# A change to a kernel

A Trainium2 kernel in Tile for eight cores. Each change is traced through the code before it is run; then its result is given, and at the end why.

## The inputs

From the reference program:

~~~python
kernel_name = 'mk_flamingo_gated_d1_seqx_r8_1472a2'
~~~

The reference program's inputs, by name, type and shape, before any split over the cores:

~~~text
x: bfloat16 [4, 256, 256]
ctx_2048: bfloat16 [4, 1601, 256]
g_xattn: bfloat16 [1]
g_ffn: bfloat16 [1]
L0_xattn_Wq: bfloat16 [256, 256]
L0_xattn_bq: bfloat16 [256]
L0_xattn_Wkv: bfloat16 [256, 512]
L0_xattn_bkv: bfloat16 [512]
L0_xattn_Wp: bfloat16 [256, 256]
L0_xattn_bp: bfloat16 [256]
L0_ffn_router_w: bfloat16 [64, 256]
L0_ffn_gate_up_proj: bfloat16 [64, 128, 256]
L0_ffn_down_proj: bfloat16 [64, 256, 64]
L0_ffn_shared_gate_w: bfloat16 [64, 256]
L0_ffn_shared_up_w: bfloat16 [64, 256]
L0_ffn_shared_down_w: bfloat16 [256, 64]
L0_ffn_shared_expert_gate_w: bfloat16 [1, 256]
~~~

## The kernel

This version passes the check below. Parts that the changes do not touch are left out, as marked.

~~~python
import math
import concourse.bass as bass
import concourse.tile as tile
from concourse import mybir
f32 = mybir.dt.float32
bf16 = mybir.dt.bfloat16
f16 = mybir.dt.float16
ALU = mybir.AluOpType
ACT = mybir.ActivationFunctionType
AX = mybir.AxisListType
PSUM = bass.MemoryType.PSUM
RG = [list(range(8))]
NCH = 51
QB = 256
NQB = 4
MAGIC = 12582912.0
LN255 = math.log(255.0)
PAD = -30000.0
LEAD = 15
BETA = 0.3
FILL = 0.7
DENSITY = 0.45
WIN = 1.7
AXES = ("core_a", "core_b", "hbm")
def input_shard_spec():
    return {
        "L0_ffn_gate_up_proj": (AXES, None, None),
        "L0_ffn_down_proj": (AXES, None, None),
    }
def kernel(tc, ins, outs):
    nc = tc.nc
    ET = mybir.EngineType
    from contextlib import ExitStack
    with ExitStack() as es:
        cp = es.enter_context(tc.tile_pool(name="const", bufs=1))
        wk = es.enter_context(tc.tile_pool(name="work", bufs=2))
        pp = es.enter_context(tc.tile_pool(name="ps", bufs=1, space=PSUM))
        with tc.manual_schedule(engines={ET.PE, ET.Activation, ET.DVE, ET.Pool}):
            body(tc, nc, ins, outs, cp, wk, pp, es)
def body(tc, nc, ins, outs, cp, wk, pp, es):
    from contextlib import ExitStack
    pro = ExitStack()
    pr = pro.enter_context(tc.tile_pool(name="pro", bufs=1))
# ... lines 44 to 47 left out
    def ps2(shape=(128, 1024), dt=f32):
        return pp.tile(list(shape), dt, tag="mx", name="mx", bufs=2)
    def ps1(shape=(128, 512), dt=f32):
        return pp.tile(list(shape), dt, tag="st", name="st", bufs=3)
    def psa(shape=(128, 512), dt=f32):
        return pp.tile(list(shape), dt, tag="acc", name="acc", bufs=1)
    pid = nc.sync.partition_id()
    wqkv = pr.tile([128, 2, 768], bf16, name="wqkv")
    nc.scalar.dma_start(out=wqkv[:, :, 256:768], in_=ins["L0_xattn_Wkv"][:, :].rearrange("(k p) n -> p k n", p=128))
    bkv = pr.tile([128, 512], bf16, name="bkv")
# ... lines 58 to 60 left out
    bqb = pr.tile([128, 256], bf16, name="bqb")
    nc.scalar.dma_start(out=bqb[:], in_=ins["L0_xattn_bq"][:].unsqueeze(0).to_broadcast([128, 256]))
    xt = pr.tile([128, 256], bf16, name="xt")
    nc.sync.dma_start(out=xt[:], in_=x[bass.ds(pid * 128, 128), :])
    cxl = pr.tile([128, 7, 256], bf16, tag="c35", name="cxl", bufs=2)
# ... lines 66 to 69 left out
    gts = cp.tile([128, 2, 1], bf16, name="gts")
    nc.sync.dma_start(out=gts[:, 0, :], in_=ins["g_xattn"][:].unsqueeze(0).to_broadcast([128, 1]))
    nc.sync.dma_start(out=gts[:, 1, :], in_=ins["g_ffn"][:].unsqueeze(0).to_broadcast([128, 1]))
    gun = pr.tile([128, 8, 256], bf16, name="gun")
    nc.sync.dma_start(out=gun[:], in_=ins["L0_ffn_gate_up_proj"][:, :, :].rearrange("e n f -> n e f"))
    dn = pr.tile([128, 2, 8, 64], bf16, name="dn")
    for k in range(2):
        nc.sync.dma_start(out=dn[:, k], in_=ins["L0_ffn_down_proj"][:, k * 128:(k + 1) * 128, :].rearrange("e p i -> p e i"))
    wp = cp.tile([32, 8, 256], bf16, name="wp")
    nc.sync.dma_start(out=wp[:], in_=ins["L0_xattn_Wp"][:, :].rearrange("(r p) f -> p r f", p=32))
    bp = cp.tile([1, 256], bf16, name="bp")
    nc.sync.dma_start(out=bp[:], in_=ins["L0_xattn_bp"][:].unsqueeze(0))
    rwn = cp.tile([65, 256], bf16, name="rwn")
    nc.sync.dma_start(out=rwn[0:64, :], in_=ins["L0_ffn_router_w"][:, :])
    nc.sync.dma_start(out=rwn[64:65, :], in_=ins["L0_ffn_shared_expert_gate_w"][:, :])
    sgun = cp.tile([128, 256], bf16, name="sgun")
    nc.sync.dma_start(out=sgun[0:64, :], in_=ins["L0_ffn_shared_gate_w"][:, :])
    nc.sync.dma_start(out=sgun[64:128, :], in_=ins["L0_ffn_shared_up_w"][:, :])
    sdn = cp.tile([128, 2, 64], bf16, name="sdn")
    nc.sync.dma_start(out=sdn[:], in_=ins["L0_ffn_shared_down_w"][:, :].rearrange("(k p) i -> p k i", p=128))
    xm = cp.tile([128, NQB, 256], bf16, name="xm")
# ... lines 91 to 93 left out
    identf = cp.tile([128, 128], f32, name="identf")
    nc.gpsimd.memset(identf[:], 1.0)
    nc.gpsimd.affine_select(out=identf[:], in_=identf[:], compare_op=ALU.is_equal, fill=0.0, base=0, pattern=[[-1, 128]], channel_multiplier=1)
    identb = cp.tile([128, 128], bf16, name="identb")
    nc.gpsimd.tensor_copy(identb[:], identf[:])
    identh = cp.tile([128, 128], f16, name="identh")
    nc.gpsimd.tensor_copy(identh[:], identf[:])
    onesb = cp.tile([128, 128], bf16, name="onesb")
    nc.gpsimd.memset(onesb[:], 1.0)
    zerob = cp.tile([128, 256], bf16, name="zerob")
    nc.gpsimd.memset(zerob[:], 0.0)
    chalf = cp.tile([128, 1], f32, name="chalf")
    nc.gpsimd.memset(chalf[:], -0.5)
    cmagic = cp.tile([128, 1], f32, name="cmagic")
    nc.gpsimd.memset(cmagic[:], MAGIC)
    cnmagic = cp.tile([128, 1], f32, name="cnmagic")
    nc.gpsimd.memset(cnmagic[:], -MAGIC)
    onesf = cp.tile([1, 2], f32, name="onesf")
    nc.gpsimd.memset(onesf[:], 1.0)
    onesh = cp.tile([128, 32], f16, name="onesh")
    nc.gpsimd.memset(onesh[:], 1.0)
    c1024 = cp.tile([128, 128], f16, name="c1024")
    nc.gpsimd.memset(c1024[:], 1024.0)
    qaug = cp.tile([128, 8, 2, 4, 32], f16, name="qaug")
    kaug = pr.tile([128, 2, NCH, 32], f16, name="kaug")
    padm = cp.tile([128, 2], f32, name="padm")
    def late_constants():
        nc.gpsimd.memset(qaug[:], 0.0)
        nc.gpsimd.memset(qaug[:, :, :, :, 18:19], 1.0)
        nc.gpsimd.memset(kaug[:], 0.0)
        nc.gpsimd.memset(kaug[:, :, :, 16:18], 1.0)
        nc.gpsimd.memset(padm[:], 0.0)
        nc.gpsimd.affine_select(out=padm[:, 0:1], in_=padm[:, 0:1], compare_op=ALU.is_ge, fill=PAD, base=-1, pattern=[[0, 1]], channel_multiplier=1)
        nc.gpsimd.affine_select(out=padm[:, 1:2], in_=padm[:, 1:2], compare_op=ALU.is_ge, fill=PAD, base=-14, pattern=[[0, 1]], channel_multiplier=1)
        nc.gpsimd.affine_select(out=padm[:, 1:2], in_=padm[:, 1:2], compare_op=ALU.is_ge, fill=PAD, base=18, pattern=[[0, 1]], channel_multiplier=-1)
        for h in range(2):
            nc.gpsimd.tensor_copy(kaug[:, h, 48, 18:19], padm[:, 0:1])
            nc.gpsimd.tensor_copy(kaug[:, h, 50, 18:19], padm[:, 1:2])
    sel = cp.tile([128, 2, 18], f32, name="sel")
    sel4 = cp.tile([128, 32], bf16, name="sel4")
    selA = cp.tile([128, 2, 32], f32, name="selA")
    selS = cp.tile([128, 32], f32, name="selS")
    gmask = cp.tile([128, 4, 16], f32, name="gmask")
    corrT = cp.tile([32, 2], f32, name="corrT")
    def selectors():
        nc.gpsimd.memset(sel[:], 0.0)
        nc.gpsimd.memset(selA[:], 0.0)
        nc.gpsimd.memset(selS[:], 0.0)
        nc.gpsimd.memset(gmask[:], 0.0)
        for j in range(2):
            nc.gpsimd.memset(selS[64 + 32 * j:65 + 32 * j, :], 1.0)
        for j in range(4):
            rows = slice(32 * j, 32 * j + 32)
            for h in range(2):
                if j < 2:
                    nc.gpsimd.tensor_copy(sel[rows, h, 0:16], identf[rows, 32 * j + 16 * h:32 * j + 16 * h + 16])
                else:
                    nc.gpsimd.tensor_copy(sel[rows, h, 14 + j:15 + j], identf[rows, 32 * j:32 * j + 1])
            nc.gpsimd.tensor_copy(sel4[rows, :], identf[rows, 32 * j:32 * j + 32])
    ksend = pr.tile([128, 8, 8, 32], f16, tag="c4", name="ksend", bufs=2)
    vsend = pr.tile([128, 8, 7, 32], f32, name="vsend")
    xT = pr.tile([128, 2, 128], bf16, name="xT")
    cxT = pr.tile([128, 7, 2, 128], bf16, tag="c35", name="cxT", bufs=2)
    s6 = cp.tile([128, 6], f32, name="s6")
    mv = cp.tile([128, 2], f32, name="mv")
    ve = cp.tile([128, 1], f32, name="ve")
    rs4 = cp.tile([128, 1], f32, name="rs4")
    bq4 = pr.tile([128, 256], f32, name="bq4")
    def ctx_tr(c0, c1, eng):
        pt = ps1((128, 4, 2, 128), bf16)
        for c in range(c0, c1):
            for k in range(2):
                nc.tensor.transpose(pt[:, c - c0, k, :], cxl[:, c, k * 128:(k + 1) * 128], identb[:])
        f = nc.scalar.copy if eng == 0 else nc.vector.tensor_copy
        f(cxT[:, c0:c1], pt[:, 0:c1 - c0])
    def kv_proj(dst, c):
        nc.tensor.matmul(dst, lhsT=onesb[:], rhs=bkv[:], start=True, stop=False)
        for k in range(2):
            nc.tensor.matmul(dst, lhsT=cxT[:, c, k, :], rhs=wqkv[:, k, 256:768], start=False, stop=(k == 1))
    def quant(dst, src, g0, n):
        sh = [128, n, 16]
        sc = pr.tile(sh, f32, name=f"qs{n}", bufs=2)
        rc = pr.tile(sh, f32, name=f"qr{n}", bufs=2)
        t1 = pr.tile(sh + [16], f32, name=f"qt{n}", bufs=2)
        s4 = src.rearrange("p n (g d) -> p n g d", d=16)
        nc.vector.tensor_reduce(out=sc[:], in_=s4, axis=AX.X, op=ALU.max, apply_absolute_value=True)
        nc.vector.tensor_scalar(out=sc[:], in0=sc[:], scalar1=1.0 / 127.0, scalar2=1e-8, op0=ALU.mult, op1=ALU.max)
        nc.vector.reciprocal(rc[:], sc[:])
        nc.vector.tensor_tensor(out=t1[:], in0=s4, in1=rc[:].unsqueeze(3).to_broadcast(sh + [16]), op=ALU.mult)
        fl = t1[:].rearrange("p n g d -> p (n g d)")
        nc.scalar.activation(fl, fl, ACT.Identity, bias=cmagic[:])
        yield
        nc.vector.tensor_scalar(out=fl, in0=fl, scalar1=MAGIC - 127.0, scalar2=MAGIC + 127.0, op0=ALU.max, op1=ALU.min)
        for i in range(n):
            nc.vector.scalar_tensor_tensor(
                out=ksend[:, :, g0 + i, :].rearrange("p s (h d) -> p s h d", h=2),
                in0=t1[:, i].rearrange("p (s h) d -> p s h d", h=2), scalar=-MAGIC,
                in1=sc[:, i].rearrange("p (s h) -> p s h", h=2).unsqueeze(3).to_broadcast([128, 8, 2, 16]),
                op0=ALU.add, op1=ALU.mult)
        yield
    nc.vector.bn_stats(s6[:], xt[:])
    nc.vector.bn_aggr(mv[:], s6[:])
    nc.vector.tensor_scalar(out=ve[:], in0=mv[:, 1:2], scalar1=1e-5, scalar2=None, op0=ALU.add)
    nc.gpsimd.tensor_tensor(out=rs4[:], in0=ve[:], in1=chalf[:], op=ALU.pow)
    nc.gpsimd.tensor_scalar(out=rs4[:], in0=rs4[:], scalar1=-0.25, scalar2=0.0, op0=ALU.mult, op1=ALU.add)
    nc.gpsimd.tensor_scalar(out=bq4[:], in0=bqb[:], scalar1=0.25, scalar2=0.0, op0=ALU.mult, op1=ALU.add)
    late_constants()
    def kvpair(cs):
        t = ps2((128, 2, 512))
        for n, c in enumerate(cs):
            kv_proj(t[:, n, :], c)
        return t
    def vout(t, n, c):
        nc.scalar.copy(vsend[:, :, c, :], t[:, n, 256:512].rearrange("p (s m) -> p s m", s=8))
    pt = ps1((128, 4, 2, 128), bf16)
    for k in range(2):
        nc.tensor.transpose(pt[:, 1, k, :], xt[:, k * 128:(k + 1) * 128], identb[:])
    for k in range(2):
        nc.tensor.transpose(pt[:, 0, k, :], cxl[:, 6, k * 128:(k + 1) * 128], identb[:])
    nc.scalar.copy(xT[:], pt[:, 1])
    nc.scalar.copy(cxT[:, 6], pt[:, 0])
    ctx_tr(0, 2, 0)
    ctx_tr(2, 6, 1)
# ... lines 217 to 219 left out
    csb = pr.tile([128, 256], f32, name="csb")
    nc.scalar.copy(csb[:], pcs[:, 0:256])
    tD = ps2((128, 2, 512))
    for k in range(2):
        nc.tensor.matmul(tD[:, 1, 0:256], lhsT=xT[:, k, :], rhs=wqkv[:, k, 0:256], start=(k == 0), stop=(k == 1))
    kv_proj(tD[:, 0, :], 6)
    kq = pr.tile([128, 2, 256], f32, name="kq")
    nc.vector.scalar_tensor_tensor(out=kq[:, 1, :], in0=csb[:], scalar=mv[:, 0:1], in1=tD[:, 1, 0:256], op0=ALU.mult, op1=ALU.subtract)
    nc.vector.scalar_tensor_tensor(out=kq[:, 1, :], in0=kq[:, 1, :], scalar=rs4[:], in1=bq4[:], op0=ALU.mult, op1=ALU.add)
    nc.scalar.copy(kq[:, 0, :], tD[:, 0, 0:256])
    vout(tD, 0, 6)
    qD = quant(None, kq[:], 6, 2)
    tA = kvpair((0, 1))
    next(qD)
    qA = quant(None, tA[:, :, 0:256], 0, 2)
    next(qA)
    next(qD)
    vout(tA, 0, 0)
    vout(tA, 1, 1)
    tB = kvpair((2, 3))
    qB = quant(None, tB[:, :, 0:256], 2, 2)
    next(qB)
    next(qA)
    vout(tB, 0, 2)
    vout(tB, 1, 3)
    tC = kvpair((4, 5))
    qC = quant(None, tC[:, :, 0:256], 4, 2)
    next(qC)
    next(qB)
    next(qC)
    vout(tC, 0, 4)
    vout(tC, 1, 5)
    recvk = pr.tile([128, 8, 256], f16, tag="c4", name="recvk", bufs=2)
    recvv = pr.tile([128, 8, 224], f32, name="recvv")
    with tc.collective(replica_groups=RG, shared_outs=[recvk[:]], sems=1) as cc:
        inc = cc.remote_dma_broadcast_einops(recvk[:], ksend[:].rearrange("p s c n -> p (s c n)"), remote_sem=cc.sems[0], rearrange="R p (S t) -> S p R t")
        cc.wait_inc(cc.sems[0], inc, acquire=[recvk[:]])
    with tc.collective(replica_groups=RG, shared_outs=[recvv[:]], sems=1) as cc:
        inc = cc.remote_dma_broadcast_einops(recvv[:], vsend[:].rearrange("p s c n -> p (s c n)"), remote_sem=cc.sems[0], rearrange="R p (S t) -> S p R t")
        cc.wait_inc(cc.sems[0], inc, acquire=[recvv[:]])
    selectors()
    rk = recvk[:].rearrange("p r (c h d) -> p r c h d", c=8, h=2)
    KT = [cp.tile([128, 1920], f16, name=f"KT{h}") for h in range(2)]
    QT1 = [cp.tile([128, 1024], f16, name=f"QT1_{h}") for h in range(2)]
    QT2 = [cp.tile([128, 1024], f16, name=f"QT2_{h}") for h in range(2)]
    def k_copy(h, eng, i0, i1):
        for i in range(i0, i1):
            eng(kaug[:, h, 8 * i:8 * i + 8, 0:16], rk[:, :, i, h, :])
    def k_rest(h, eng):
        for c, r in ((48, 0), (49, 7), (50, 6)):
            eng(kaug[:, h, c, 0:16], rk[:, r, 6, h, :])
    def k_tr(h, b, eng):
        pt = ps1((128, 4, 128), f16)
        for i in range(4):
            c = (b * 4 + i) * 4
            nc.tensor.transpose(pt[:, i, :], kaug[:, h, c:c + 4, :].rearrange("p c n -> p (c n)"), identh[:])
        eng(KT[h][:, b * 512:(b + 1) * 512], pt[:].rearrange("p i n -> p (i n)"))
    def k_tr_rest(h, eng):
        pt = ps1((32, 3, 128), f16)
        for i in range(3):
            nc.tensor.transpose(pt[:, i, :], kaug[:, h, 48 + i, :], identh[:])
        eng(KT[h][0:32, 1536:1920], pt[:].rearrange("p i n -> p (i n)"))
    def q_copy(h, eng):
        for rep in range(4):
            eng(qaug[:, :, h, rep, 0:16], rk[:, :, 7, h, :])
    def qtr(dst, t, h):
        nc.tensor.transpose(dst, qaug[:, t, h, :, :].rearrange("p r c -> p (r c)"), identh[:])
    def q_tr(h, t0, n, eng):
        pt = ps1((128, 512), f16)
        for t in range(n):
            qtr(pt[:, t * 128:(t + 1) * 128], t0 + t, h)
        eng(QT1[h][:, t0 * 128:(t0 + n) * 128], pt[:, 0:n * 128])
    V, S, G = nc.vector.tensor_copy, nc.scalar.copy, nc.gpsimd.tensor_copy
    q_copy(0, V)
    k_copy(0, V, 0, 6)
    k_rest(0, S)
    q_tr(0, 0, 2, S)
    k_tr(0, 0, V)
    k_tr(0, 1, S)
    k_tr(0, 2, S)
    k_tr_rest(0, S)
    q_copy(1, S)
    k_copy(1, G, 0, 6)
    k_rest(1, G)
    pmax = cp.tile([128, 2, 8, 8], f32, name="pmax")
    nm = cp.tile([128, 2, 8], f32, name="nm")
    vi = cp.tile([128, NCH, 32], f16, name="vi")
    svb = cp.tile([128, 32], f32, name="svb")
    corr = cp.tile([128, 32], f32, name="corr")
    units = [(qb, h) for qb in range(NQB) for h in range(2)]
    def p1_steps(qb, h):
        lt = lambda j, t: QT1[h][32 * j:32 * j + 32, t * 128:(t + 1) * 128]
        kt = lambda j, a, b: KT[h][32 * j:32 * j + 32, a:b]
        def full(t, g):
            def f():
                two = ps2()
                j0, blk = 2 * (g % 2), g // 2
                for q in range(2):
                    nc.tensor.matmul(two[:, q * 512:(q + 1) * 512], lhsT=lt(j0 + q, t), rhs=kt(j0 + q, blk * 512, (blk + 1) * 512), start=True, stop=True)
                nc.vector.tensor_reduce(out=pmax[:, h, t, g:g + 1], in_=two[:], axis=AX.X, op=ALU.max)
            return f
        def rest():
            two = ps2((128, 2, 512))
            ts = slice(2 * qb, 2 * qb + 2)
            for i in range(2):
                nc.tensor.matmul(two[:, i, 0:275], lhsT=lt(0, 2 * qb + i), rhs=kt(0, 1536, 1811), start=True, stop=True)
            nc.vector.tensor_reduce(out=pmax[:, h, ts, 6], in_=two[:, :, 0:275], axis=AX.X, op=ALU.max)
            nc.vector.tensor_reduce(out=nm[:, h, ts], in_=pmax[:, h, ts, 0:7], axis=AX.X, op=ALU.max, negate=True)
            nb4 = nm[:, h, ts].unsqueeze(2).to_broadcast([128, 2, 4])
            nc.vector.tensor_scalar(out=qaug[:, ts, h, :, 16], in0=nb4, scalar1=LN255, scalar2=None, op0=ALU.add)
            nc.vector.scalar_tensor_tensor(out=qaug[:, ts, h, :, 17], in0=nb4, scalar=LN255, in1=qaug[:, ts, h, :, 16], op0=ALU.add, op1=ALU.subtract)
        return [full(2 * qb + g // 6, g % 6) for g in range(12)] + [rest]
    def qt2(qb, h):
        pt = ps1((128, 256), f16)
        for t2 in range(2):
            qtr(pt[:, t2 * 128:(t2 + 1) * 128], 2 * qb + t2, h)
        nc.scalar.copy(QT2[h][:, qb * QB:(qb + 1) * QB], pt[:])
    lo = [(((0, 2 * b), (0, 2 * b + 1)), ((1, 2 * b), (1, 2 * b + 1))) for b in range(6)]
    hi = [(((2, 2 * b), (2, 2 * b + 1)), ((3, 2 * b), (3, 2 * b + 1))) for b in range(6)]
    last = (((0, 12), (0, 13)), ((0, 14),))
    cid = lambda j, i: 4 * i + j if i < 12 else 36 + i
    accS = {}
    orecvs = {}
    ust = {}
    def st_fill(u, k, prs):
        qb, h = units[u]
        d = ust[(u, k)] = {"chunks": [cid(j, i) for pr in prs for (j, i) in pr]}
        n = len(d["chunks"]) * 256
        E = d["E"] = wk.tile([128, 1024], f16, name="E", bufs=5)
        off = 0
        dsts = []
        for pr in prs:
            dst = ps1()
            for q, (j, i) in enumerate(pr):
                nc.tensor.matmul(dst[:, q * 256:(q + 1) * 256], lhsT=KT[h][32 * j:32 * j + 32, i * 128:(i + 1) * 128], rhs=QT2[h][32 * j:32 * j + 32, qb * QB:(qb + 1) * QB], start=True, stop=True)
            m = len(pr) * 256
            nc.scalar.activation(E[:, off:off + m], dst[:, 0:m], ACT.Exp)
            off += m
        R = d["R"] = wk.tile([128, 1024], f16, name="R", bufs=4)
        nc.gpsimd.tensor_scalar(out=R[:, 0:n], in0=E[:, 0:n], scalar1=1.0, scalar2=1024.0, op0=ALU.mult, op1=ALU.add)
    def accmm(u, k):
        if u not in accS:
# ... lines 362 to 365 left out
        def av(q):
            g = q % 2
            nc.tensor.matmul(acc[32 * g:32 * g + 32, 0:256], lhsT=vi[:, d["chunks"][q], :], rhs=d["R"][:, q * 256:(q + 1) * 256], start=(k == 0 and q < 2), stop=True, skip_group_check=True)
        def sm(q):
            g = 3 if q == 3 else 2
            nc.tensor.matmul(acc[32 * g:32 * g + 32, 0:256], lhsT=onesh[:], rhs=d["E"][:, q * 256:(q + 1) * 256], start=(k == 0 and q in (0, 3)), stop=True, skip_group_check=True)
        for f, q in ((sm, 0), (av, 0), (av, 1), (sm, 1), (av, 2), (av, 3), (sm, 2), (sm, 3)):
            if q < n:
                f(q)
    def acc_out(u):
        a = wk.tile([128, 256], f32, name=f"accS{units[u][1]}", bufs=2)
        nc.scalar.copy(a[:], accS[u][0][:, 0:256])
        accS[u][1] = a
    def exchange(qb, src):
        orecv = wk.tile([32, 8, 32], bf16, name="orecv", bufs=4)
        with tc.collective(replica_groups=RG, shared_outs=[orecv[:]], sems=1) as cc:
            inc = cc.remote_dma_broadcast_einops(orecv[:], src[:], remote_sem=cc.sems[0], rearrange="R p (S t) -> S p R t")
            cc.wait_inc(cc.sems[0], inc, acquire=[orecv[:]])
        orecvs[qb] = orecv
    def finish(qb):
        po = ps1((128, 4, 18))
        for t in range(2):
            for h in range(2):
                nc.tensor.matmul(po[:, 2 * t + h, :], lhsT=accS[2 * qb + h][1][:, t * 128:(t + 1) * 128], rhs=sel[:, h, :], start=True, stop=True)
        r4 = wk.tile([128, 4, 1], f32, name="r4")
        nc.vector.tensor_reduce(out=r4[:, :, 0], in_=po[:, :, 16:18], axis=AX.X, op=ALU.add)
        nc.vector.reciprocal(r4[:], r4[:])
        nc.vector.tensor_scalar(out=r4[:], in0=r4[:], scalar1=1e-8, scalar2=None, op0=ALU.max)
        pn = wk.tile([128, 2, 32], f32, name="pn")
        pg = pn[:].rearrange("p t (h d) -> p (t h) d", h=2)
        nc.vector.tensor_tensor(out=pg.rearrange("p (t h) d -> p t h d", h=2), in0=po[:, :, 0:16].rearrange("p (t h) d -> p t h d", h=2), in1=corr[:].rearrange("p (h d) -> p h d", h=2).unsqueeze(1).to_broadcast([128, 2, 2, 16]), op=ALU.subtract)
        nc.vector.tensor_tensor(out=pg, in0=pg, in1=r4[:].to_broadcast([128, 4, 16]), op=ALU.mult)
        yield
        pt = ps1()
        for t in range(2):
            nc.tensor.transpose(pt[0:32, t * 128:(t + 1) * 128], pn[:, t, :], identf[:])
        pay = wk.tile([32, 256], bf16, name="pay", bufs=4)
        nc.scalar.copy(pay[:], pt[0:32, 0:256])
        yield
        yield
        yield
        exchange(qb, pay)
    tg = cp.tile([128, 2], f32, name="tg")
    hg = cp.tile([128, 1], f32, name="hg")
    wsend = pr.tile([128, 3072], bf16, name="wsend")
    wall = cp.tile([128, 8, 3072], bf16, name="wall")
    rwT = cp.tile([128, 2, 65], f32, name="rwT")
    sgT = cp.tile([128, 2, 128], bf16, name="sgT")
    sdT = cp.tile([64, 256], bf16, name="sdT")
    vfl = recvv[:].rearrange("p r n -> p (r n)")
    def v_scale():
        vm = cp.tile([128, 32], f32, name="vm")
        nc.vector.tensor_reduce(out=vm[:], in_=vfl.rearrange("p (c n) -> p n c", n=32), axis=AX.X, op=ALU.max, apply_absolute_value=True)
        yield
        yield
        pv = ps1()
        nc.tensor.transpose(pv[0:32, 0:128], vm[:], identf[:])
        vmx = cp.tile([32, 1], f32, name="vmx")
        nc.vector.tensor_reduce(out=vmx[:], in_=pv[0:32, 0:128], axis=AX.X, op=ALU.max)
        vmb = cp.tile([32, 128], f32, name="vmb")
        nc.vector.tensor_scalar(out=vmb[:], in0=identf[0:32, :], scalar1=0.0, scalar2=vmx[:], op0=ALU.mult, op1=ALU.add)
        yield
        pv2 = ps1()
        nc.tensor.matmul(pv2[:, 0:32], lhsT=vmb[:], rhs=identf[0:32, 0:32], start=True, stop=True)
        nc.vector.tensor_scalar(out=svb[:], in0=pv2[:, 0:32], scalar1=1.0 / 127.0, scalar2=1e-8, op0=ALU.mult, op1=ALU.max)
        rvb = cp.tile([128, 32], f32, name="rvb")
        nc.vector.reciprocal(rvb[:], svb[:])
        nc.gpsimd.tensor_tensor(out=vfl.rearrange("p (c n) -> p c n", n=32), in0=vfl.rearrange("p (c n) -> p c n", n=32), in1=rvb[:].unsqueeze(1).to_broadcast([128, 56, 32]), op=ALU.mult)
        yield
        yield
        yield
        yield
        nc.scalar.activation(vfl, vfl, ACT.Identity, bias=cmagic[:])
        vq = pr.tile([128, 8, 7, 32], f16, tag="c35", name="vq", bufs=2)
        vqf = vq[:].rearrange("p r c n -> p (r c n)")
        nc.scalar.activation(vqf, vfl, ACT.Identity, bias=cnmagic[:])
        yield
        yield
        yield
        for i in range(6):
            nc.vector.tensor_scalar(out=vi[:, 8 * i:8 * i + 8, :], in0=vq[:, :, i, :], scalar1=-127.0, scalar2=127.0, op0=ALU.max, op1=ALU.min)
        for c, r in ((48, 0), (49, 7), (50, 6)):
            nc.vector.tensor_scalar(out=vi[:, c, :], in0=vq[:, r, 6, :], scalar1=-127.0, scalar2=127.0, op0=ALU.max, op1=ALU.min)
        yield
        pv = ps1()
        for c in range(NCH):
            nc.tensor.matmul(pv[:, 0:32], lhsT=c1024[:], rhs=vi[:, c, :], start=(c == 0), stop=(c == NCH - 1))
        nc.vector.tensor_tensor(out=corr[:], in0=pv[:, 0:32], in1=svb[:], op=ALU.mult)
        nc.vector.tensor_tensor(out=sel[:, :, 0:16], in0=sel[:, :, 0:16], in1=svb[:].rearrange("p (h d) -> p h d", h=2), op=ALU.mult)
        yield
        pc = ps1()
        nc.tensor.matmul(pc[0:32, 0:2], lhsT=corr[0:1, :], rhs=onesf[:], start=True, stop=True)
        nc.vector.tensor_reduce(out=corrT[:], in_=identf[0:32, 0:32].rearrange("p (h c) -> p h c", h=2), axis=AX.X, op=ALU.add)
        nc.vector.tensor_tensor(out=corrT[:], in0=corrT[:], in1=pc[0:32, 0:2], op=ALU.mult)
        for h in range(2):
            nc.gpsimd.tensor_copy(selA[:, h, 16 * h:16 * h + 16], sel[:, h, 0:16])
    def w_gu(k):
        pt = ps1((128, 8, 128), bf16)
        for e in range(8):
            nc.tensor.transpose(pt[:, e, :], gun[:, e, k * 128:(k + 1) * 128], identb[:])
        for gu in range(2):
            nc.scalar.copy(wsend[:, gu * 1024 + k * 512:gu * 1024 + (k + 1) * 512].rearrange("p (e i) -> p e i", e=8), pt[:, :, gu * 64:(gu + 1) * 64])
    def w_dn():
        pt = ps1((128, 4, 2, 128), bf16)
        for p in range(4):
            for k in range(2):
                nc.tensor.transpose(pt[:, p, k, :], dn[:, k, 2 * p:2 * p + 2, :].rearrange("p e i -> p (e i)"), identb[:])
        nc.scalar.copy(wsend[:, 2048:3072], pt[:].rearrange("p q k n -> p (q k n)"))
    def w_gather():
        with tc.collective(replica_groups=RG, shared_outs=[wall[:]], sems=1) as cc:
            inc = cc.remote_dma_broadcast_einops(wall[:], wsend[:], remote_sem=cc.sems[0], repeat="R p f -> S p R f")
            cc.wait_inc(cc.sems[0], inc, acquire=[wall[:]])
    def w_small():
        pt = ps1((128, 1024), bf16)
# ... lines 480 to 492 left out
        def __init__(self, tag):
            self.tag, self.owner, self.users = tag, None, []
# ... lines 495 to 499 left out
    def op(engs, fn, deps=(), alloc=(), use=(), act=2000):
        o = Op()
        o.engs, o.fn, o.alloc, o.end, o.eng, o.bonus, o.act = engs, fn, list(alloc), None, None, 0.0, act
        o.deps = [d for d in deps if d is not None] + [b.owner for b in use if b.owner is not None]
        for b in alloc:
            b.owner = o
            b.users.append(o)
        for b in use:
            b.users.append(o)
        ops.append(o)
        return o
# ... lines 511 to 563 left out
    copier = {"S": nc.scalar.copy, "V": nc.vector.tensor_copy}
    elementwise = {"V": nc.vector, "G": nc.gpsimd}
    yo3 = cp.tile([96, 256], bf16, name="yo3")
    def tail_ops(qb, arrived):
        T = {}
        def tt(shape, dt, name):
            if name not in T:
                T[name] = tail_pool[0].tile(shape, dt, name=name, bufs=4)
            return T[name]
# ... lines 573 to 575 left out
        def out_proj(hf):
            def f(e):
                orecv = orecvs[qb]
                if hf == 0:
                    po = T["po"] = small()
                    nc.tensor.matmul(po[:, 0:256], lhsT=onesb[0:1, :], rhs=bp[:], start=True, stop=False, skip_group_check=True)
                po = T["po"]
                for r in range(4 * hf, 4 * hf + 4):
                    for j in range(4):
                        nc.tensor.matmul(po[32 * j:32 * j + 32, 0:256], lhsT=orecv[:, r, :], rhs=wp[:, r, :], start=False, stop=(r == 7), skip_group_check=True)
            return f
        def x1_stats(e):
            x1 = tt([128, 256], f32, "x1")
            nc.vector.scalar_tensor_tensor(out=x1[:], in0=T["po"][:, 0:256], scalar=tg[:, 0:1], in1=xm[:, qb, :], op0=ALU.mult, op1=ALU.add)
            s6 = tt([128, 6], f32, "ts6")
            nc.vector.bn_stats(s6[:], x1[:])
            m2 = tt([128, 2], f32, "tm2")
            nc.vector.bn_aggr(m2[:], s6[:])
            r2 = tt([128, 1], f32, "tr2")
            nc.vector.tensor_scalar(out=r2[:], in0=m2[:, 1:2], scalar1=1e-5, scalar2=None, op0=ALU.add)
        def rstd(e):
            nc.gpsimd.tensor_tensor(out=T["tr2"][:], in0=T["tr2"][:], in1=chalf[:], op=ALU.pow)
        def norm(e):
            hh = tt([128, 256], f32, "hh")
            nc.vector.tensor_scalar(out=hh[:], in0=T["x1"][:], scalar1=T["tm2"][:, 0:1], scalar2=T["tr2"][:], op0=ALU.subtract, op1=ALU.mult)
        def h_tr(e):
            ph = T["ph"] = small()
            for k in range(2):
                nc.tensor.transpose(ph[:, k * 128:(k + 1) * 128], T["hh"][:, k * 128:(k + 1) * 128], identf[:])
        def h_b(e):
            hTb = tt([128, 2, 128], bf16, "hTb")
            copier[e](hTb[:].rearrange("p k n -> p (k n)"), T["ph"][:, 0:256])
        def h_f(e):
            hT = tt([128, 2, 128], f32, "hT")
            copier[e](hT[:].rearrange("p k n -> p (k n)"), T["ph"][:, 0:256])
        def logits(e):
            pl = T["pl"] = small()
            for k in range(2):
                nc.tensor.matmul(pl[:, 0:65], lhsT=T["hT"][:, k, :], rhs=rwT[:, k, :], start=(k == 0), stop=(k == 1))
            for k in range(2):
                nc.tensor.matmul(pl[:, 128:256], lhsT=T["hTb"][:, k, :], rhs=sgT[:, k, :], start=(k == 0), stop=(k == 1))
        def lg_copy(e):
            lg = tt([128, 256], f32, "lg")
            copier[e](lg[:, 0:65], T["pl"][:, 0:65])
            copier[e](lg[:, 128:256], T["pl"][:, 128:256])
        def top8(e):
            lg = T["lg"]
            t8 = tt([128, 8], f32, "t8")
            nc.vector.max(t8[:], lg[:, 0:64])
            nmx = tt([128, 1], f32, "nmx")
            nc.vector.tensor_scalar(out=nmx[:], in0=t8[:, 0:1], scalar1=-1.0, scalar2=None, op0=ALU.mult)
            lr = tt([128, 64], f32, "lr")
            nc.vector.match_replace(lr[:], t8[:], lg[:, 0:64], -1e30)
        def exps(e):
            lg = T["lg"]
            ea = tt([128, 64], f32, "ea")
            eb = tt([128, 64], f32, "eb")
            nc.scalar.activation(ea[:], lg[:, 0:64], ACT.Exp, bias=T["nmx"][:])
            nc.scalar.activation(eb[:], T["lr"][:], ACT.Exp, bias=T["nmx"][:])
        def shared_tanh(e):
            lg = T["lg"]
            sg = tt([128, 1], f32, "sg")
            ths = tt([128, 64], f32, "ths")
            nc.scalar.activation(sg[:], lg[:, 64:65], ACT.Tanh, scale=0.5)
            nc.scalar.activation(ths[:], lg[:, 128:192], ACT.Tanh, scale=0.5)
        def weights(e):
            cm = tt([128, 64], f32, "cm")
            cs = tt([128, 1], f32, "cs")
            nc.vector.scalar_tensor_tensor(out=cm[:], in0=T["ea"][:], scalar=1.0, in1=T["eb"][:], op0=ALU.mult, op1=ALU.subtract, accum_out=cs[:])
            nc.vector.reciprocal(cs[:], cs[:])
            nc.vector.scalar_tensor_tensor(out=cm[:], in0=cm[:], scalar=cs[:], in1=gmask[:].rearrange("p j e -> p (j e)"), op0=ALU.mult, op1=ALU.mult)
            cw = tt([128, 16], f32, "cw")
            nc.vector.tensor_reduce(out=cw[:], in_=cm[:].rearrange("p (j e) -> p e j", j=4), axis=AX.X, op=ALU.add)
        def shared(e):
            lg, sg, ths = T["lg"], T["sg"], T["ths"]
            nc.gpsimd.tensor_scalar(out=sg[:], in0=sg[:], scalar1=0.5, scalar2=0.5, op0=ALU.mult, op1=ALU.add)
            nc.gpsimd.tensor_tensor(out=sg[:], in0=sg[:], in1=hg[:], op=ALU.mult)
        def shared2(e):
            lg, sg, ths = T["lg"], T["sg"], T["ths"]
            nc.vector.scalar_tensor_tensor(out=ths[:], in0=ths[:], scalar=1.0, in1=lg[:, 128:192], op0=ALU.add, op1=ALU.mult)
            acts = tt([128, 64], bf16, "acts")
            nc.vector.scalar_tensor_tensor(out=acts[:], in0=ths[:], scalar=sg[:], in1=lg[:, 192:256], op0=ALU.mult, op1=ALU.mult)
        def gate_up(qt, gu):
            def f(e):
                if gu == 0:
                    T["gu", qt] = small((128, 2, 256))
                t = T["gu", qt]
                for k in range(2):
                    w0 = gu * 1024 + k * 512 + qt % 2 * 256
                    for j in range(4):
                        nc.tensor.matmul(t[32 * j:32 * j + 32, gu, :], lhsT=T["hTb"][:, k, 0:32], rhs=wall[:, 2 * j + qt // 2, w0:w0 + 256], start=(gu == 0 and k == 0), stop=(k == 1), skip_group_check=True)
            return f
        def tanh(qt):
            def f(e):
                if qt == 0:
                    T["th"] = tail_pool[0].tile([128, 4, 256], f32, name="th", bufs=3)
                nc.scalar.activation(T["th"][:, qt, :], T["gu", qt][:, 0, :], ACT.Tanh, scale=0.5)
            return f
        def gated(qt):
            def f(e):
                t, th = T["gu", qt], T["th"]
                nc.vector.scalar_tensor_tensor(out=th[:, qt, :], in0=th[:, qt, :], scalar=1.0, in1=t[:, 0, :], op0=ALU.add, op1=ALU.mult)
                nc.vector.tensor_tensor(out=th[:, qt, :], in0=th[:, qt, :], in1=t[:, 1, :], op=ALU.mult)
            return f
        def weigh(qt):
            def f(e):
                act = tt([128, 1024], bf16, "act")
                elementwise[e].tensor_tensor(out=act[:, qt * 256:(qt + 1) * 256].rearrange("p (e i) -> p e i", e=4), in0=T["th"][:, qt, :].rearrange("p (e i) -> p e i", e=4), in1=T["cw"][:, qt * 4:qt * 4 + 4].unsqueeze(2).to_broadcast([128, 4, 64]), op=ALU.mult)
            return f
        def act_tr(hf):
            def f(e):
                pa = T["pa", hf] = small((128, 1024), bf16)
                for b in range(4):
                    nc.tensor.transpose(pa[:, b * 128:(b + 1) * 128], T["act"][:, (hf * 4 + b) * 128:(hf * 4 + b + 1) * 128], identb[:])
                if hf == 1:
                    nc.tensor.transpose(pa[0:64, 512:640], T["acts"][:], identb[:])
            return f
        def a_copy(hf):
            def f(e):
                aT = tt([128, 8, 128], bf16, "aT")
                copier[e](aT[:].rearrange("p b n -> p (b n)")[:, hf * 512:(hf + 1) * 512], T["pa", hf][:, 0:512])
            return f
        def as_copy(e):
            asT = tt([64, 128], bf16, "asT")
            copier[e](asT[:], T["pa", 1][0:64, 512:640])
        def down(hf):
            def f(e):
                if hf == 0:
                    T["y"] = small()
                y = T["y"]
                for b in range(4 * hf, 4 * hf + 4):
                    for j in range(4):
                        w0 = 2048 + (b % 4) * 256
                        nc.tensor.matmul(y[32 * j:32 * j + 32, 0:256], lhsT=T["aT"][:, b, 32 * j:32 * j + 32], rhs=wall[:, 2 * j + b // 4, w0:w0 + 256], start=(b == 0), stop=(b == 7), skip_group_check=True)
                if hf == 1:
                    nc.tensor.matmul(y[0:32, 0:256], lhsT=T["asT"][:, 0:32], rhs=sdT[:], start=False, stop=True, skip_group_check=True)
            return f
        def y_copy(e):
            ysb = tt([128, 256], bf16, "ysb")
            copier[e](ysb[:], T["y"][:, 0:256])
        c0 = 32 * (qb % 3)
        def y_sum(e):
            T["pf"] = small()
            nc.tensor.matmul(T["pf"][c0:c0 + 32, 0:256], lhsT=sel4[:], rhs=T["ysb"][:], start=True, stop=True)
        def y_out(e):
            dst = yo3[c0:c0 + 32, :] if qb < 3 else tt([32, 256], bf16, "yo")[:]
            nc.vector.tensor_tensor(out=dst, in0=T["pf"][c0:c0 + 32, 0:256], in1=T["x1"][c0:c0 + 32, :], op=ALU.add)
# ... lines 723 to 746 left out
        sh = op({"G": 0.35}, shared, [sht])
        sh = op({"V": 0.4}, shared2, [sh, sht])
# ... lines 749 to 761 left out
    def gather(src, dst, stores):
        def f(e):
            every = tail_pool[0].tile(list(dst), bf16, name=f"every{len(stores)}")
            with tc.collective(replica_groups=RG, shared_outs=[every[:]], sems=1) as cc:
                inc = cc.remote_dma_broadcast_einops(every[:], src(), remote_sem=cc.sems[0], repeat="R p f -> S p R f")
                cc.wait_inc(cc.sems[0], inc, acquire=[every[:]])
            for qb, p0 in stores:
                nc.sync.dma_start(out=out[qb * QB:(qb + 1) * QB, :].rearrange("(r p) f -> p r f", p=32), in_=every[p0:p0 + 32])
        return f
    def last_finish():
        F = {}
        def mm(h):
            def f(e):
                po = F["po", h] = ps1((32, 2, 256))
                a = accS[6 + h][1]
                nc.tensor.matmul(po[:, 1, :], lhsT=selS[:], rhs=a[:], start=True, stop=True, skip_group_check=True)
                nc.tensor.matmul(po[:, 0, :], lhsT=selA[:, h, :], rhs=a[:], start=True, stop=True, skip_group_check=True)
            return f
        def rec(h):
            def f(e):
                fr = tail_pool[0].tile([32, 2, 256], f32, name="fr", bufs=2)
                r, F["n", h] = fr[:, 0, :], fr[:, 1, :]
                F["r", h] = r
                nc.vector.reciprocal(r, F["po", h][:, 1, :])
                nc.vector.tensor_scalar(out=r, in0=r, scalar1=1e-8, scalar2=None, op0=ALU.max)
            return f
        def nrm(h):
            def f(e):
                nc.vector.scalar_tensor_tensor(out=F["n", h], in0=F["po", h][:, 0, :], scalar=corrT[:, h:h + 1], in1=F["r", h], op0=ALU.subtract, op1=ALU.mult)
            return f
        def add(e):
            F["pay"] = wk.tile([32, 256], bf16, name="pay", bufs=4)
            nc.vector.tensor_tensor(out=F["pay"][:], in0=F["n", 0], in1=F["n", 1], op=ALU.add)
        def exch(e):
            exchange(3, F["pay"])
        return mm, rec, nrm, add, exch
    def endgame(s0):
# ... lines 799 to 808 left out
        def acc_op(s, prev):
            u, k = divmod(s, 13)
            al = [accb[7]] if u == 7 and k == 0 else []
            us = [accb[6]] if u == 6 else [accb[7]]
            us = [] if al else us
            return op({"T": 0.56}, lambda e: accmm(u, k), [prev, Rop.get(s), state.get("out6")], al, us + [Eb[s], Rb[s]])
        def out_op(u, prev):
            return op({"S": 0.27}, lambda e: acc_out(u), [prev], [], [accb[u]])
        def qt_op():
            b = Buf("st")
            def a(e):
                pt = state["pt"] = ps1((128, 256), f16)
                for t2 in range(2):
                    qtr(pt[:, t2 * 128:(t2 + 1) * 128], 6 + t2, 1)
            def c(e):
                copier[e](QT2[1][:, 3 * QB:4 * QB], state["pt"][:])
            first = op({"V": 1.4}, None)
            op({"T": 0.3}, a, [first], [b])
            return op({"S": 0.27, "V": 0.33}, c, [], [], [b])
        def step(s, prs, q):
            u, k = divmod(s, 13)
            qb, h = units[u]
            d = ust[(u, k)] = {"chunks": [cid(j, i) for pr in prs for (j, i) in pr]}
            n = len(d["chunks"]) * 256
            b = Buf("mx")
            Eb[s], Rb[s] = Buf("E"), Buf("R")
            def st(e):
                d["ps"] = ps2()
                for qq in range(2):
                    for x, pr in enumerate(prs):
                        if qq < len(pr):
                            j, i = pr[qq]
                            nc.tensor.matmul(d["ps"][:, x * 512 + qq * 256:x * 512 + (qq + 1) * 256], lhsT=KT[h][32 * j:32 * j + 32, i * 128:(i + 1) * 128], rhs=QT2[h][32 * j:32 * j + 32, qb * QB:(qb + 1) * QB], start=True, stop=True)
            def ex(e):
                d["E"] = wk.tile([128, 1024], f16, name="E", bufs=5)
                nc.scalar.activation(d["E"][:, 0:n], d["ps"][:, 0:n], ACT.Exp)
            def rnd(e):
                R = d["R"] = wk.tile([128, 1024], f16, name="R", bufs=4)
                elementwise[e].tensor_scalar(out=R[:, 0:n], in0=d["E"][:, 0:n], scalar1=1.0, scalar2=1024.0, op0=ALU.mult, op1=ALU.add)
            op({"T": 0.28}, st, [q], [b], (), 900)
            e1 = op({"S": 0.92}, ex, [], [Eb[s]], [b])
# ... lines 850 to 852 left out
        for s in range(s0, NS):
            u, k = divmod(s, 13)
            if k == 0:
                los, his = list(lo), list(hi)
                q7 = qt_op()
            prs = last if k == 12 else (None, None)
            if k < 12:
                a = (his if len(his) >= len(los) else los)
                prs = a.pop(0)
            step(s, prs, q7 if u == 7 else None)
        mm, rec, nrm, add, exch = last_finish()
        fin = []
        for s in range(s0 - 3, NS):
            prev = acc_op(s, prev)
            if s % 13 == 12:
                u = s // 13
                h = u - 6
                o = out_op(u, prev)
                state["out6"] = o if u == 6 else None
                b = Buf("st")
                o = op({"T": 0.9}, mm(h), [o], [b])
                r = op({"V": 0.75}, rec(h), [], [], [b])
                fin.append(op({"V": 0.4}, nrm(h), [r], [], [b]))
        o = op({"V": 0.3}, add, fin)
        o = op({"G": 1.0}, exch, [o])
        a2a = op({"N": 1.4}, None, [o])
        t3, T3, f3 = tail_ops(3, a2a)
        ts = [tail_ops(qb, f3 if qb == 9 else None)[0] for qb in range(3)]
        o = op({"G": 1.0}, gather(lambda: yo3[:], (96, 8, 256), [(0, 0), (1, 32), (2, 64)]), ts + [a2a])
        g = op({"G": 1.0}, gather(lambda: T3["yo"][:], (32, 8, 256), [(3, 0)]), [t3])
        op({"N": 4.0}, None, [g]).bonus = 50.0
        pro.close()
        tail_pool.append(es.enter_context(tc.tile_pool(name="tail", bufs=1)))
        run_ops()
    p1 = []
    for u, (qb, h) in enumerate(units):
        sts = p1_steps(qb, h)
        p1 += [(f, u if k == 12 else None) for k, f in enumerate(sts)]
    ready = {}
    def run_p1(i):
        if i < len(p1):
            p1[i][0]()
            if p1[i][1] is not None:
                ready[p1[i][1]] = i
    jobs = []
    def run_jobs():
        for g in list(jobs):
            if next(g, 1) == 1:
                jobs.remove(g)
    def seq(*fs):
        for f in fs:
            f()
            yield
    jobs.append(v_scale())
    jobs.append(seq(
        lambda: q_tr(1, 0, 2, S), lambda: k_tr(1, 0, S), lambda: k_tr(1, 1, S), lambda: (k_tr(1, 2, S), k_tr_rest(1, S)),
        lambda: q_tr(0, 2, 3, S), lambda: q_tr(1, 2, 3, S), lambda: q_tr(0, 5, 3, S), lambda: q_tr(1, 5, 3, S),
        lambda: w_gu(0), lambda: w_gu(1), w_dn, w_gather, w_small))
    for i in range(LEAD):
        run_p1(i)
        run_jobs()
        if 0 in ready and ready[0] == i - 1:
            qt2(*units[0])
    NS = 13 * 8
    s0 = NS - LEAD
    cur = None
    for s in range(s0):
# ... lines 920 to 926 left out
        if k == 12:
            prs = last
        else:
            want = his if (i % 13) % 2 == 0 else los
            prs = (want or his or los).pop(0)
        st_fill(u, k, prs)
        run_p1(i)
        if s >= 3:
            u3, k3 = divmod(s - 3, 13)
            accmm(u3, k3)
            if k3 == 12:
                acc_out(u3)
                if u3 % 2 == 1:
                    jobs.append(finish(u3 // 2))
        run_jobs()
    cur = (los, his)
    while jobs:
        run_jobs()
    endgame(s0)
~~~

## The check

Each version is built for the chip and then run in the instruction-level simulator with its race detector on. The run must end, and the outputs must be finite and agree with the reference within bounds. A version can fail by a data race, a semaphore race, a deadlock, NaN or inf, wrong values, a read of memory that it has not written, or a refusal by the build. The simulator fills memory that was never written with NaN and refuses most reads of bytes that still belong to an earlier tile. Tile gives a tile its slot at its first write; tiles of one tag take their slots in the order in which the code first writes them, while other ready work may be reordered; a deadlock over slots is found when the kernel is built.

## Change 1, to the kernel above

~~~diff
--- before.py
+++ after.py
@@ -150,7 +150,7 @@
                 else:
                     nc.gpsimd.tensor_copy(sel[rows, h, 14 + j:15 + j], identf[rows, 32 * j:32 * j + 1])
             nc.gpsimd.tensor_copy(sel4[rows, :], identf[rows, 32 * j:32 * j + 32])
-    ksend = pr.tile([128, 8, 8, 32], f16, tag="c4", name="ksend", bufs=2)
+    ksend = [pr.tile([128, 8, 4, 32], f16, name=f"ksend{i}") for i in range(2)]
     vsend = pr.tile([128, 8, 7, 32], f32, name="vsend")
     xT = pr.tile([128, 2, 128], bf16, name="xT")
     cxT = pr.tile([128, 7, 2, 128], bf16, tag="c35", name="cxT", bufs=2)
@@ -170,11 +170,11 @@
         nc.tensor.matmul(dst, lhsT=onesb[:], rhs=bkv[:], start=True, stop=False)
         for k in range(2):
             nc.tensor.matmul(dst, lhsT=cxT[:, c, k, :], rhs=wqkv[:, k, 256:768], start=False, stop=(k == 1))
-    def quant(dst, src, g0, n):
+    def quant(src, to, n, e2):
         sh = [128, n, 16]
-        sc = pr.tile(sh, f32, name=f"qs{n}", bufs=2)
-        rc = pr.tile(sh, f32, name=f"qr{n}", bufs=2)
-        t1 = pr.tile(sh + [16], f32, name=f"qt{n}", bufs=2)
+        sc = pr.tile(sh, f32, name=f"qs{n}", bufs=3)
+        rc = pr.tile(sh, f32, name=f"qr{n}", bufs=3)
+        t1 = pr.tile(sh + [16], f32, name=f"qt{n}", bufs=3)
         s4 = src.rearrange("p n (g d) -> p n g d", d=16)
         nc.vector.tensor_reduce(out=sc[:], in_=s4, axis=AX.X, op=ALU.max, apply_absolute_value=True)
         nc.vector.tensor_scalar(out=sc[:], in0=sc[:], scalar1=1.0 / 127.0, scalar2=1e-8, op0=ALU.mult, op1=ALU.max)
@@ -183,13 +183,17 @@
         fl = t1[:].rearrange("p n g d -> p (n g d)")
         nc.scalar.activation(fl, fl, ACT.Identity, bias=cmagic[:])
         yield
-        nc.vector.tensor_scalar(out=fl, in0=fl, scalar1=MAGIC - 127.0, scalar2=MAGIC + 127.0, op0=ALU.max, op1=ALU.min)
+        e2.tensor_scalar(out=fl, in0=fl, scalar1=MAGIC - 127.0, scalar2=MAGIC + 127.0, op0=ALU.max, op1=ALU.min)
+        if e2 is nc.gpsimd:
+            e2.tensor_scalar(out=fl, in0=fl, scalar1=1.0, scalar2=-MAGIC, op0=ALU.mult, op1=ALU.add)
         for i in range(n):
-            nc.vector.scalar_tensor_tensor(
-                out=ksend[:, :, g0 + i, :].rearrange("p s (h d) -> p s h d", h=2),
-                in0=t1[:, i].rearrange("p (s h) d -> p s h d", h=2), scalar=-MAGIC,
-                in1=sc[:, i].rearrange("p (s h) -> p s h", h=2).unsqueeze(3).to_broadcast([128, 8, 2, 16]),
-                op0=ALU.add, op1=ALU.mult)
+            a = t1[:, i].rearrange("p (s h) d -> p s h d", h=2)
+            b = sc[:, i].rearrange("p (s h) -> p s h", h=2).unsqueeze(3).to_broadcast([128, 8, 2, 16])
+            o = to[i][0][:, :, to[i][1], :].rearrange("p s (h d) -> p s h d", h=2)
+            if e2 is nc.gpsimd:
+                e2.tensor_tensor(out=o, in0=a, in1=b, op=ALU.mult)
+            else:
+                e2.scalar_tensor_tensor(out=o, in0=a, scalar=-MAGIC, in1=b, op0=ALU.add, op1=ALU.mult)
         yield
     nc.vector.bn_stats(s6[:], xt[:])
     nc.vector.bn_aggr(mv[:], s6[:])
@@ -228,46 +232,24 @@
     nc.vector.scalar_tensor_tensor(out=kq[:, 1, :], in0=kq[:, 1, :], scalar=rs4[:], in1=bq4[:], op0=ALU.mult, op1=ALU.add)
     nc.scalar.copy(kq[:, 0, :], tD[:, 0, 0:256])
     vout(tD, 0, 6)
-    qD = quant(None, kq[:], 6, 2)
-    tA = kvpair((0, 1))
-    next(qD)
-    qA = quant(None, tA[:, :, 0:256], 0, 2)
-    next(qA)
-    next(qD)
-    vout(tA, 0, 0)
-    vout(tA, 1, 1)
-    tB = kvpair((2, 3))
-    qB = quant(None, tB[:, :, 0:256], 2, 2)
-    next(qB)
-    next(qA)
-    vout(tB, 0, 2)
-    vout(tB, 1, 3)
-    tC = kvpair((4, 5))
-    qC = quant(None, tC[:, :, 0:256], 4, 2)
-    next(qC)
-    next(qB)
-    next(qC)
-    vout(tC, 0, 4)
-    vout(tC, 1, 5)
-    recvk = pr.tile([128, 8, 256], f16, tag="c4", name="recvk", bufs=2)
+    k0, k1 = ksend
+    V, S, G = nc.vector.tensor_copy, nc.scalar.copy, nc.gpsimd.tensor_copy
+    recvk = [pr.tile([128, 8, 128], f16, name=f"recvk{i}") for i in range(2)]
     recvv = pr.tile([128, 8, 224], f32, name="recvv")
-    with tc.collective(replica_groups=RG, shared_outs=[recvk[:]], sems=1) as cc:
-        inc = cc.remote_dma_broadcast_einops(recvk[:], ksend[:].rearrange("p s c n -> p (s c n)"), remote_sem=cc.sems[0], rearrange="R p (S t) -> S p R t")
-        cc.wait_inc(cc.sems[0], inc, acquire=[recvk[:]])
-    with tc.collective(replica_groups=RG, shared_outs=[recvv[:]], sems=1) as cc:
-        inc = cc.remote_dma_broadcast_einops(recvv[:], vsend[:].rearrange("p s c n -> p (s c n)"), remote_sem=cc.sems[0], rearrange="R p (S t) -> S p R t")
-        cc.wait_inc(cc.sems[0], inc, acquire=[recvv[:]])
-    selectors()
-    rk = recvk[:].rearrange("p r (c h d) -> p r c h d", c=8, h=2)
+    def all_to_all(dst, src):
+        with tc.collective(replica_groups=RG, shared_outs=[dst[:]], sems=1) as cc:
+            inc = cc.remote_dma_broadcast_einops(dst[:], src[:].rearrange("p s c n -> p (s c n)"), remote_sem=cc.sems[0], rearrange="R p (S t) -> S p R t")
+            cc.wait_inc(cc.sems[0], inc, acquire=[dst[:]])
+    rk = [r[:].rearrange("p r (c h d) -> p r c h d", c=4, h=2) for r in recvk]
     KT = [cp.tile([128, 1920], f16, name=f"KT{h}") for h in range(2)]
     QT1 = [cp.tile([128, 1024], f16, name=f"QT1_{h}") for h in range(2)]
     QT2 = [cp.tile([128, 1024], f16, name=f"QT2_{h}") for h in range(2)]
     def k_copy(h, eng, i0, i1):
         for i in range(i0, i1):
-            eng(kaug[:, h, 8 * i:8 * i + 8, 0:16], rk[:, :, i, h, :])
+            eng(kaug[:, h, 8 * i:8 * i + 8, 0:16], rk[i // 2 > 0][:, :, i if i < 2 else i - 2, h, :])
     def k_rest(h, eng):
         for c, r in ((48, 0), (49, 7), (50, 6)):
-            eng(kaug[:, h, c, 0:16], rk[:, r, 6, h, :])
+            eng(kaug[:, h, c, 0:16], rk[0][:, r, 2, h, :])
     def k_tr(h, b, eng):
         pt = ps1((128, 4, 128), f16)
         for i in range(4):
@@ -281,7 +263,7 @@
         eng(KT[h][0:32, 1536:1920], pt[:].rearrange("p i n -> p (i n)"))
     def q_copy(h, eng):
         for rep in range(4):
-            eng(qaug[:, :, h, rep, 0:16], rk[:, :, 7, h, :])
+            eng(qaug[:, :, h, rep, 0:16], rk[0][:, :, 3, h, :])
     def qtr(dst, t, h):
         nc.tensor.transpose(dst, qaug[:, t, h, :, :].rearrange("p r c -> p (r c)"), identh[:])
     def q_tr(h, t0, n, eng):
@@ -289,18 +271,35 @@
         for t in range(n):
             qtr(pt[:, t * 128:(t + 1) * 128], t0 + t, h)
         eng(QT1[h][:, t0 * 128:(t0 + n) * 128], pt[:, 0:n * 128])
-    V, S, G = nc.vector.tensor_copy, nc.scalar.copy, nc.gpsimd.tensor_copy
-    q_copy(0, V)
-    k_copy(0, V, 0, 6)
-    k_rest(0, S)
+    qD = quant(kq[:], [(k0, 2), (k0, 3)], 2, nc.gpsimd)
+    tA = kvpair((0, 1))
+    next(qD)
+    qA = quant(tA[:, :, 0:256], [(k0, 0), (k0, 1)], 2, nc.vector)
+    next(qA)
+    next(qD)
+    vout(tA, 0, 0)
+    vout(tA, 1, 1)
+    tB = kvpair((2, 3))
+    next(qA)
+    all_to_all(recvk[0], k0)
+    qB = quant(tB[:, :, 0:256], [(k1, 0), (k1, 1)], 2, nc.vector)
+    next(qB)
+    vout(tB, 0, 2)
+    vout(tB, 1, 3)
+    tC = kvpair((4, 5))
+    qC = quant(tC[:, :, 0:256], [(k1, 2), (k1, 3)], 2, nc.vector)
+    next(qC)
+    next(qB)
+    q_copy(0, S)
+    k_copy(0, S, 0, 2)
     q_tr(0, 0, 2, S)
-    k_tr(0, 0, V)
-    k_tr(0, 1, S)
-    k_tr(0, 2, S)
-    k_tr_rest(0, S)
-    q_copy(1, S)
-    k_copy(1, G, 0, 6)
-    k_rest(1, G)
+    k_tr(0, 0, S)
+    next(qC)
+    all_to_all(recvk[1], k1)
+    vout(tC, 0, 4)
+    vout(tC, 1, 5)
+    all_to_all(recvv, vsend)
+    selectors()
     pmax = cp.tile([128, 2, 8, 8], f32, name="pmax")
     nm = cp.tile([128, 2, 8], f32, name="nm")
     vi = cp.tile([128, NCH, 32], f16, name="vi")
@@ -328,7 +327,7 @@
             nb4 = nm[:, h, ts].unsqueeze(2).to_broadcast([128, 2, 4])
             nc.vector.tensor_scalar(out=qaug[:, ts, h, :, 16], in0=nb4, scalar1=LN255, scalar2=None, op0=ALU.add)
             nc.vector.scalar_tensor_tensor(out=qaug[:, ts, h, :, 17], in0=nb4, scalar=LN255, in1=qaug[:, ts, h, :, 16], op0=ALU.add, op1=ALU.subtract)
-        return [full(2 * qb + g // 6, g % 6) for g in range(12)] + [rest]
+        return [full(2 * qb + n // 2 % 2, 2 * (n // 4) + n % 2) for n in range(12)] + [rest]
     def qt2(qb, h):
         pt = ps1((128, 256), f16)
         for t2 in range(2):
@@ -899,15 +898,21 @@
         for g in list(jobs):
             if next(g, 1) == 1:
                 jobs.remove(g)
+    def later(n, g):
+        for _ in range(n):
+            yield
+        yield from g
     def seq(*fs):
         for f in fs:
             f()
             yield
-    jobs.append(v_scale())
     jobs.append(seq(
+        lambda: (k_copy(0, S, 2, 6), k_rest(0, S)), lambda: k_tr(0, 1, S), lambda: (k_tr(0, 2, S), k_tr_rest(0, S)),
+        lambda: (q_copy(1, S), k_copy(1, G, 0, 6), k_rest(1, G)), lambda: None,
         lambda: q_tr(1, 0, 2, S), lambda: k_tr(1, 0, S), lambda: k_tr(1, 1, S), lambda: (k_tr(1, 2, S), k_tr_rest(1, S)),
         lambda: q_tr(0, 2, 3, S), lambda: q_tr(1, 2, 3, S), lambda: q_tr(0, 5, 3, S), lambda: q_tr(1, 5, 3, S),
         lambda: w_gu(0), lambda: w_gu(1), w_dn, w_gather, w_small))
+    jobs.append(later(6, v_scale()))
     for i in range(LEAD):
         run_p1(i)
         run_jobs()
~~~

### Trace

1. Hunks in order.
 - `ksend` becomes two f16 tiles `ksend0` and `ksend1`, each [128, 8, 4, 32], and leaves tag `c4`.
 - `quant` takes `src, to, n, e2`. Tags `qs2`, `qr2`, `qt2` go from 2 to 3 slots.
 - The second half of `quant` runs on `e2`, with a Pool form in three operations.
 - `recvk` becomes two tiles [128, 8, 128], `all_to_all` wraps the collective, and `rk` becomes a list.
 - `k_copy`, `k_rest` and `q_copy` are re-indexed.
 - The prologue interleaves the quantizers, three exchanges and the first half-0 copies and transposes.
 - `p1_steps` visits (t, g) in another order.
 - The job list gains five entries, and `v_scale` is delayed by `later(6, ...)`.

2. Does each quantized chunk land where its reader looks? `qD` writes `[(k0, 2), (k0, 3)]` from `kq[:, 0]` (chunk 6) and `kq[:, 1]` (queries). `k_rest` reads `rk[0][:, r, 2, h, :]` and `q_copy` reads `rk[0][:, :, 3, h, :]`, which match. `qA` fills k0 slots 0 and 1 with chunks 0 and 1. `qB` fills k1 slots 0 and 1 with chunks 2 and 3, and `qC` fills slots 2 and 3 with chunks 4 and 5. In `k_copy`, i=0 and 1 give `rk[False]`, index i; i=2 gives `rk[True]`, index 0; i=5 gives index 3. All eight chunk positions agree.

3. Do the exchange shapes agree? The source per partition is 8·4·32 = 1024 elements, split `(S t)` as 8 × 128. The destination is [128, 8, 128]. The view `(c h d)` with c=4, h=2 leaves d=16. The widths in the copies are 16 on both sides.

4. Is every byte of k0 written before `all_to_all(recvk[0], k0)`? By then `next(qD)` and `next(qA)` have each run twice, so slots 2, 3 (Pool) and 0, 1 (DVE) are written. Each generator does its stores between its first and second `yield`. For k1, the second `next(qB)` and second `next(qC)` precede `all_to_all(recvk[1], k1)`. Two engines write k0, but both are traced writers of one tile that the collective reads, so its send depends on both.

5. Are the Pool operands legal? The Trainium skill's PSUM page says GpSimd cannot access PSUM. In `qD` the source is `kq`, an SBUF tile, and Pool itself only touches `t1`, `sc` and `k0`, all SBUF. The PSUM sources `tA`, `tB`, `tC` go through `nc.vector` and read PSUM only in the first half. `tensor_scalar` and `tensor_tensor` are forms already issued on Pool here.

6. Does the Pool form compute the same value? After the clamp, `t1` lies in [MAGIC−127, MAGIC+127]. The second step multiplies by 1.0 and adds −MAGIC, giving an integer from −127 to 127 exactly in fp32. The third multiplies by `sc` into f16. The DVE form does the same add and multiply in one instruction, so the result agrees.

7. Do three slots of `qt2` serve four quantizers? First writes run qD, qA, qB, qC. qC needs a slot that qD or qA has left; their last reads are in the second `next(qD)` and the second `next(qA)`, both before the first `next(qC)`. Growth is 128 + 128 + 2048 = 2304 bytes; the split of `c4` keeps 2·4096 = 4·2048 bytes. The growth is small.

8. Can the `mx` slots block? Two slots: tD, tA, then tB needs tD free. Its readers (`kq` instructions, the ACT copy, `vout(tD, 0, 6)`) come earlier. tC needs tA, read by the first `next(qA)` and two `vout` calls, both issued earlier. The first p1 tile needs tB and the second tC; `next(qB)`, `next(qC)` and their `vout` calls all precede the loop. No cycle.

9. ACT now runs `q_copy(0, S)`, which depends on the first exchange, ahead of `vout(tC, ...)`. Could the exchange depend on that blocked ACT work? The first exchange needs only qD and qA, whose ACT `Identity` steps are earlier on the queue. qC's `Identity` is also issued by the first `next(qC)`, before `q_copy`. The second exchange therefore needs nothing behind the wait, and recvv comes after `vout(tC)`. No engine waits on work queued after its own wait.

10. Does the first transpose read filled `kaug`? `k_copy(0, S, 0, 2)` writes chunks 0 to 15 and `k_tr(0, 0, S)` reads chunks 0 to 15. Columns 16 to 31 come from `late_constants()`, issued earlier. `q_tr(0, 0, 2, S)` follows `q_copy(0, S)`.

11. p1 order: n=0..3 gives (t,g) = (0,0),(0,1),(1,0),(1,1), block 0. n=4..7 gives g=2,3, block 1. n=8..11 gives g=4,5, block 2; n=12 is `rest`. All twelve pairs appear once, so `pmax[..., 0:7]` is filled before its maximum.

12. Are the key blocks there in time? `run_p1(i)` precedes `run_jobs()`. Run 0 copies chunks 16 to 50, run 1 makes block 1, run 2 makes block 2 and the rest. Step i=4 first reads block 1, i=8 block 2, i=12 the rest. Half 1: run 3 copies, run 5 makes QT1 tiles 0 and 1, runs 6 to 8 make KT[1]. Unit 1 starts at i=13. Unit 2 starts at i=26 and needs `q_tr(0, 2, 3, S)`, run 9.

13. Could a `rest` put its bias columns in `qaug` before `q_tr` reads those tiles? `rest` of unit 0 at i=12 writes t=0,1 of half 0, read in the prologue. Unit 1's at i=25 writes t=0,1 of half 1, read in run 5. The last `q_tr` is run 12 and unit 2's `rest` is i=38. QT1 therefore still gets zeros there.

14. Does the delay of `v_scale` miss a reader? Its segment 0 now falls in run 6. Counting yields, `vi` is written in segment 10, run 16, which is s=1. `accmm` first runs at s=3. Segment 11 (run 17) makes `corr` and scaled `sel`, and segment 12 (run 18) makes `selA`; `finish(0)` is appended only after unit 1 ends. `selectors()` is issued before all of these. Parts of `accmm` are not printed, but its call is at `if s >= 3`.

15. `vq` takes tag `c35` after `cxl` and `cxT`; `cxl`'s transposes are in the prologue. The longer job list puts `w_gather` in run 16 and `w_small` in run 17, and `while jobs` drains before `endgame`, which is the consumer of `wall`. Names `V`, `S`, `G` are bound before every use.

16. Weighing: no step leaves a fault. The riskiest new access is the early read of half-filled `kaug` and `KT[0]` while the second exchange is outstanding. It is closed by the new order `2 * (n // 4) + n % 2` together with jobs 0 to 2 running before i=4. The left-out parts of `start`, `step` and `run_ops` are not touched by the diff. The forecast is that the version passes.

Verdict before the run: it passes the check (chance of passing: 88 in 100).

### Result

The version passed the check.

## Why change 1 passed

A near version read memory that it had not written, or went out of bounds:

~~~text
concourse.bass_interp.WorkerFailure: Worker process crashed during simulation: 1 (exit code 1), 2 (exit code 1), 3 (exit code 1), 4 (exit code 1), 5 (exit code 1), 6 (exit code 1), 7 (exit code 1), 8 (exit code 1)
Worker 1 raised RuntimeError: Attempt to read data for sbuf tensor vi_384 (id: 75) accessed memory that's uninitialized
(The other workers' errors are in this exception's `raised`, and on stderr.)
~~~

From that version to this one:

~~~diff
--- before.py
+++ after.py
@@ -913,5 +913,5 @@
         lambda: q_tr(0, 2, 3, S), lambda: q_tr(1, 2, 3, S), lambda: q_tr(0, 5, 3, S), lambda: q_tr(1, 5, 3, S),
         lambda: w_gu(0), lambda: w_gu(1), w_dn, w_gather, w_small))
-    jobs.append(later(8, v_scale()))
+    jobs.append(later(6, v_scale()))
     for i in range(LEAD):
         run_p1(i)
~~~

The tightest place is the first read of `vi`. `accmm` multiplies with `lhsT=vi[:, d["chunks"][q], :]` and is first issued at `s >= 3`, before that trip's `run_jobs()`. The write is inside `v_scale()`, which advances one segment per `run_jobs()`; ten yields precede the loop that writes `vi`, so it is segment 10.

`for i in range(LEAD)` with `LEAD = 15` makes runs 0 to 14, so s=0 is run 15 and s=3 is run 18. `later(6, v_scale())` spends runs 0 to 5 on empty yields, runs segment 0 in run 6 and writes `vi` in run 16, at s=1. The reader comes two trips later and so has a producer to wait for.

The near version differs only in `later(8, v_scale())`. There segment 10 falls in run 18, the `run_jobs()` of s=3 itself, issued just after `accmm(0, 0)`. The matmul is traced with no earlier writer of `vi`, so no wait can protect it, and the message names `vi_384` as uninitialized. The reading matmul is not named; `accmm(0, 0)` is likely.

The deciding rule is in the code: the write must be issued before the read. The message shows what follows when it is not. By count, a delay of 7 would still write at s=2; not run.

On a chip. No chip run of this version is shown, and a pass in the simulator leaves that open.

The trace in hindsight. Step 14 decided it: segment 10 in "run 16, which is s=1", against a first `accmm` at s=3, is the real margin, and the recount agrees. Step 16 named the early use of `kaug` and `KT[0]` as the riskiest access, while the near version's run broke on `vi`, so the tightest margin was closed in step 14 but not singled out. The pass settles, for the simulator, the doubts over `mx` and `qt2` slots (steps 7 and 8), the ACT wait behind the first exchange (step 9) and the block timing (step 12). Step 14 noted that parts of `accmm` are not printed; its call site and the `vi` read are.

To carry over. When a generator job is delayed by a fixed number of trips, count its yields to the segment that first writes a buffer and compare that trip with the reader's first trip, including whether the reader is issued before or after the jobs in that trip.
